# A change to a kernel

A Trainium2 kernel in raw Bass. Each change is traced through the code before it is run; then its result is given, and at the end why.

## The inputs

From the reference program:

~~~python
kernel_name = 'mk_adj_preln_d2_adj_r2_819f32'
~~~

The reference program's inputs, by name, type and shape:

~~~text
x: float32 [3327, 256]
adj: float32 [3327, 3327]
L0_gnn_W1: float32 [256, 64]
L0_gnn_W2: float32 [64, 64]
L0_gnn_W3: float32 [256, 64]
L0_gnn_U1: float32 [2, 256, 256]
L0_gnn_U2: float32 [2, 256, 256]
L0_gnn_U3: float32 [2, 256, 256]
L0_gnn_gamma: float32 [256]
L0_gnn_beta: float32 [256]
L1_gnn_weight: float32 [256, 256]
L1_gnn_bias: float32 [256]
L1_gnn_node_w: float32 [256, 1]
L1_gnn_edge_w: float32 [256, 256]
~~~

## The kernel

This version passes the check below. Parts that the changes do not touch are left out, as marked.

~~~python
from contextlib import ExitStack
import numpy as np
import concourse.bass as bass
from concourse import mybir
ALU = mybir.AluOpType
ACT = mybir.ActivationFunctionType
F32 = mybir.dt.float32
F16 = mybir.dt.float16
BF16 = mybir.dt.bfloat16
I8 = mybir.dt.int8
AX = mybir.AxisListType
P = 128
N = 3327
NT = -(-N // P)
# ... lines 15 to 21 left out
NPAIR = NT // 2
# ... lines 23 to 103 left out
def phase_h(nc, sem_in, psum, sb_in, env):
# ... lines 105 to 110 left out
    with ExitStack() as c:
# ... lines 112 to 122 left out
        S = {n: sem("h_" + n) for n in (
            "ident_in", "w12_in", "wk_in", "own_dve", "own_pool", "moments", "roots_ready", "consts", "h_ready", "w12_done", "w12_ready",
# ... lines 125 to 143 left out
        def _(pool):
            own = Own(pool, S["own_pool"])
            def inverse_roots(i):
                k = slice(BATCH[i], BATCH[i + 1])
                pool.wait_ge(S["moments"], BATCH[i + 1])
# ... lines 149 to 169 left out
        def _(dve):
            own = Own(dve, S["own_dve"])
            def statistics(i):
# ... lines 173 to 175 left out
                for t in range(BATCH[i], BATCH[i + 1]):
                    nc.vector.bn_aggr(mv[:, t], stat[:, t]).then_inc(S["moments"], 1)
# ... lines 178 to 193 left out
        def _(act):
            def positive(t):
                batch = next(i for i in range(NB) if BATCH[i + 1] > t)
                act.wait_ge(S["roots_ready"], batch + 1)
                nc.scalar.activation(hb[:, t, 0:D], xs[:, t], ACT.Relu, scale=inv[:, t:t + 1], bias=nmr[:, t:t + 1]).then_inc(S["h_ready"], 1)
            def columns(t):
                act.wait_ge(S["xt_done"], t + 1)
                if t >= 2:
                    act.wait_ge(S["qk_done"], t - 1)
                nc.scalar.activation(xT[:, t % 2], psX[t % 3][:, 0:D].rearrange("p (c n) -> p c n", c=KC), ACT.Copy).then_inc(S["xt_ready"], 1)
            def high_parts(t):
                act.wait_ge(S["qk_done"], t + 1)
                nc.scalar.activation(kh2[:, t * P:(t + 1) * P], psK[t % 4][:, 0:P], ACT.Copy).then_inc(S["k_high"], 1)
                if t >= 4:
                    act.wait_ge(S["qk_low"], t - 3)
                    act.wait_ge(S["q_kept"], t - 3)
                nc.scalar.activation(q16[:, t % 4, :], psK[t % 4][:, P:2 * P], ACT.Copy).then_inc(S["q_high"], 1)
# ... lines 211 to 214 left out
            for t in range(NT + 3):
                if t < NT:
                    positive(t)
                if 1 <= t <= NT:
                    columns(t - 1)
                if t >= 3:
                    high_parts(t - 3)
        @block.tensor
        def _(pe):
            def turn(t):
                pe.wait_ge(S["h_ready"], t + 1)
                if t >= 3:
                    pe.wait_ge(S["xt_ready"], t - 2)
                for k in range(KC):
                    last = nc.tensor.transpose(psX[t % 3][:, k * P:(k + 1) * P], hb[:, t, k * P:(k + 1) * P], ident[:])
                last.then_inc(S["xt_done"], 1)
            def project(t):
                pe.wait_ge(S["xt_ready"], t + 1)
                if t >= 4:
                    pe.wait_ge(S["qk_low"], t - 3)
                for n, w in enumerate((wk2, wq2)):
                    for k in range(KC):
                        last = nc.tensor.matmul(psK[t % 4][:, n * P:(n + 1) * P], w[:, k, :], xT[:, t % 2, k, :], start=(k == 0), stop=(k == KC - 1))
                last.then_inc(S["qk_done"], 1)
# ... lines 239 to 243 left out
            for t in range(NT + 2):
                if t < NT:
                    turn(t)
# ... lines 247 to 249 left out
                if t >= 2:
                    project(t - 2)
# ... lines 252 to 266 left out
def layer_step(nc, sem_in, psum, sb_in, s, qk, s_op, a_op, env):
# ... lines 268 to 282 left out
    for g in range(TRIPLES):
        USES += [("quad", NGRP * (3 * g + r) + q) for r in roles(g) for q in range(NGRP)]
        if s == 0:
            USES += [(kind, 3 * g + r) for r in roles(g) for kind in ("turn", "su", "zu", "qk")]
    PLACE = {use: v for v, use in enumerate(USES)}
    with ExitStack() as c:
# ... lines 289 to 303 left out
        S = {n: sem(tag + n) for n in (
            "lg_done", "lg_free", "nb_ready", "exp_done", "w_ready", "rk_ready", "tr_done", "ev_done", "ax_done",
            "acc_free", "slab_used", "sa_free", "rows_zero", "rates", "a_eval", "a_begun", "a_base", "a_over", "a_sgn", "a_fac", "a_mid",
            "weights")}
# ... lines 308 to 342 left out
        def _(sp):
            def strips(i):
# ... lines 345 to 353 left out
                elif p == 0:
# ... lines 355 to 382 left out
        def _(act):
# ... lines 384 to 439 left out
            def columns(t):
                act.wait_ge(S["turned"], t + 1)
                if t >= 1:
                    act.wait_ge(S["qk_done"], t)
                    act.wait_ge(S["xt_stored"], 16 * t)
                nc.scalar.activation(xT[:], bank_of("turn", t).rearrange("p (c n) -> p c n", n=P), ACT.Copy).then_inc(S["xt_ready"], 1)
# ... lines 446 to 466 left out
            def high_parts(t):
                act.wait_ge(S["qk_done"], t + 1)
                nc.scalar.activation(kh1[:, t * P:(t + 1) * P], bank_of("qk", t)[:, 0:P], ACT.Copy).then_inc(S["k_high"], 1)
                if t >= 1:
                    act.wait_ge(S["qk_low"], t)
                    act.wait_ge(S["q_kept"], t)
                nc.scalar.activation(q16[:], bank_of("qk", t)[:, P:2 * P], ACT.Copy).then_inc(S["q_high"], 1)
            def fill(g, b):
# ... lines 475 to 486 left out
                if s == 0 and g >= 1:
                    for r in roles(g - 1):
                        t, after = 3 * (g - 1) + r, b - TURN - STRIDE * r
                        if after == 1:
                            columns(t)
# ... lines 492 to 498 left out
                        if after == 5:
                            send_attended(t)
                            high_parts(t)
# ... lines 502 to 667 left out
        def _(pe):
# ... lines 669 to 705 left out
            def claim(kind, i):
                v = PLACE[kind, i]
                if v >= 2:
# ... lines 709 to 711 left out
                    if old == "turn":
# ... lines 713 to 740 left out
            def turn(t):
                pe.wait_ge(S["sa_free"], t + 1)
                pe.wait_ge(S["acc_free"], t + 1)
                bank = claim("turn", t)
                for k in range(KC):
                    nc.tensor.transpose(bank[:, k * P:(k + 1) * P], sx_out[:, t % RSX, k * P:(k + 1) * P], ident[:])
                for k in range(KC):
                    ins = nc.tensor.transpose(bank[:, (KC + k) * P:(KC + k + 1) * P], xa_out[:, t % RXA, k * P:(k + 1) * P], ident[:])
                ins.then_inc(S["turned"], 1)
# ... lines 750 to 762 left out
            def project(t):
                bank = claim("qk", t)
                for n, w in enumerate((wk2, wq2)):
                    for k in range(KC):
                        ins = nc.tensor.matmul(bank[:, n * P:(n + 1) * P], w[:, k, :], xT[:, KC + k, :], start=(k == 0), stop=(k == KC - 1))
                ins.then_inc(S["qk_done"], 1)
# ... lines 769 to 771 left out
            for g in range(TRIPLES + 1):
                for b in range(BEATS):
                    if g >= 1:
# ... lines 775 to 780 left out
                        if s == 0:
                            for r in roles(g - 1):
                                t, after = 3 * (g - 1) + r, b - TURN - STRIDE * r
                                if after == 0:
                                    turn(t)
# ... lines 786 to 788 left out
                                    mix_attended(t)
                                if after == 4:
                                    project(t)
                    if g + 1 < TRIPLES:
                        loads = len(roles(g + 1))
                        for n in due(b, 34 - 9 * loads, 34, NCH * loads):
                            logits(3 * NCH * (g + 1) + n)
                    if g < TRIPLES:
                        first = 12 if s == 1 and g == 0 else 3
                        for i in due(b, first, BEATS - 1, NPIECE * len(roles(g))):
                            sweep(3 * NPIECE * g + i)
def flat(ap):
    return ap.rearrange("p a d -> p (a d)")
def phase_mid(nc, sem_in, psum, sb_in, env):
    ident, zu_d, x1_d = env["ident"], env["zu_d"], env["x1_d"]
    sx_d, xa_d, rinv, cinv = (env[n] for n in ("sx_d", "xa_d", "rinv", "cinv"))
    hth, htl, sup, natt_in = (env[n] for n in ("hth", "htl", "sup", "natt_in"))
    LAG = 3
    RING = 8
    CELLS = 3
    psH, psR = psum[0:4], psum[4:8]
    with ExitStack() as c:
        sb = sb_in(c)
        sem, cleared = sem_in(c)
        wt = sb("m_wt", [P, KC, D], F32)
        ew = sb("m_ew", [P, KC, D], F32)
        nw = sb("m_nw", [P, KC, 1], F32)
        gam = sb("m_gam", [P, D], F32)
        bet = sb("m_bet", [P, D], F32)
        tin = sb("m_tin", [P, RING, 5, D], F32)
        y = sb("m_y", [P, 4, D], F32)
        x1 = sb("m_x1", [P, 6, D], F32)
        h2 = sb("m_h2", [P, 4, D], F32)
        hT = sb("m_hT", [P, 4, KC, P], F32)
        stat = sb("m_stat", [P, 4, 6], F32)
        mv = sb("m_mv", [P, CELLS, 4, 2], F32)
        ve, inv, cor, nmr = (sb("m_" + n, [P, CELLS, 4], F32) for n in ("ve", "inv", "cor", "nmr"))
        power = sb("m_power", [P, 4], F32)
        t_in = [sem(f"m_tin{i}") for i in range(RING)]
        x1_stored = [sem(f"m_x1_stored{i}") for i in range(6)]
        S = {n: sem("m_" + n) for n in (
            "norm_in", "weights", "own_dve", "own_pool", "cell_clear", "moments", "roots_ready", "sum_ready", "y_ready", "x1_ready", "h2_ready",
            "ht_done", "ht_ready", "pr_done", "hi_ready", "pr_taken")}
        c.callback(cleared)
        block = c.enter_context(nc.Block())
        @block.sync
        def _(sp):
            def w2d(ap):
                return ap.rearrange("(c p) n -> p c n", p=P)
            def load(t):
                u = t % RING
                sp.dma_start(tin[:, u, 0:2, :].rearrange("p a d -> p (a d)"), sx_d[t]).then_inc(t_in[u], 16)
                sp.dma_start(tin[:, u, 2, :], xa_d[t]).then_inc(t_in[u], 16)
                sp.dma_start(tin[:, u, 3, :], zu_d[t, :, 0:D]).then_inc(t_in[u], 16)
                sp.dma_start(tin[:, u, 4, :], env["x"][:, t, :]).then_inc(t_in[u], 16)
            load(0)
            load(1)
            sp.dma_start(gam[:], env["gamma"]).then_inc(S["norm_in"], 16)
            sp.dma_start(bet[:], env["beta"]).then_inc(S["norm_in"], 16)
            for t in range(2, RING):
                load(t)
            sp.dma_start(ew[:], w2d(env["edge_w"])).then_inc(S["weights"], 16)
            sp.dma_start(wt[:], w2d(env["weight"])).then_inc(S["weights"], 16)
            sp.dma_start(nw[:, :, 0], env["node_w"]).then_inc(S["weights"], 16)
            for t in range(NT):
                sp.wait_ge(S["x1_ready"], t + 1)
                sp.dma_start(x1_d[:, t, :], x1[:, t % 6]).then_inc(x1_stored[t % 6], 16)
                if t + RING < NT:
                    load(t + RING)
            for u in range(6):
                sp.wait_ge(x1_stored[u], 16 * len(range(u, NT, 6)))
        @block.gpsimd
        def _(pool):
            own = Own(pool, S["own_pool"])
            def side_sums(t):
                u = t % RING
                pool.wait_ge(t_in[u], 64 * (t // RING + 1))
                nc.gpsimd.tensor_tensor(tin[:, u, 3], tin[:, u, 3], tin[:, u, 2], ALU.add).then_inc(S["sum_ready"], 1)
                if t == 0:
                    pool.wait_ge(S["norm_in"], 32)
                nc.gpsimd.tensor_tensor(tin[:, u, 4], tin[:, u, 4], bet[:], ALU.add).then_inc(S["sum_ready"], 1)
            def inverse_roots(i):
                k = i % CELLS
                pool.wait_ge(S["moments"], 4 * (i + 1))
                if i >= CELLS:
                    pool.wait_ge(S["h2_ready"], 2 * (i - CELLS))
                r, v, w = inv[:, k], ve[:, k], cor[:, k]
                own.link(nc.gpsimd.tensor_scalar(v, mv[:, k, :, 1], EPS, None, ALU.add))
                own.link(nc.gpsimd.tensor_tensor(r, v, power[:], ALU.pow))
                for _ in range(2):
                    own.link(nc.gpsimd.tensor_tensor(w, r, r, ALU.mult))
                    own.link(nc.gpsimd.tensor_tensor(w, w, v, ALU.mult))
                    own.link(nc.gpsimd.tensor_scalar(w, w, -0.5, 1.5, ALU.mult, ALU.add))
                    own.link(nc.gpsimd.tensor_tensor(r, r, w, ALU.mult))
                own.link(nc.gpsimd.tensor_tensor(nmr[:, k], mv[:, k, :, 0], r, ALU.mult))
                nc.gpsimd.tensor_scalar(nmr[:, k], nmr[:, k], -1.0, None, ALU.mult).then_inc(S["roots_ready"], 1)
            nc.gpsimd.memset(mv[:], 1.0).then_inc(S["cell_clear"], 1)
            own.link(nc.gpsimd.memset(power[:], -0.5))
            for t in range(4):
                side_sums(t)
            for i in range(NPAIR + 1):
                inverse_roots(i)
                for t in (2 * i + 4, 2 * i + 5):
                    if t < NT:
                        side_sums(t)
        @block.vector
        def _(dve):
            own = Own(dve, S["own_dve"])
            def add_up(t):
                u, k = t % 4, t % RING
                dve.wait_ge(t_in[k], 64 * (t // RING + 1))
                dve.wait_ge(S["sum_ready"], 2 * t + 1)
                own.link(nc.vector.scalar_tensor_tensor(out=y[:, u], in0=tin[:, k, 0], scalar=rinv[:, t:t + 1], in1=tin[:, k, 3],
                                                        op0=ALU.mult, op1=ALU.add))
                nc.vector.scalar_tensor_tensor(out=y[:, u], in0=tin[:, k, 1], scalar=cinv[:, t:t + 1], in1=y[:, u],
                                               op0=ALU.mult, op1=ALU.add).then_inc(S["y_ready"], 1)
            def statistics(v, m, w):
                for k in range(2):
                    own.link(nc.vector.bn_stats(stat[:, w + k], v[:, m + k]))
            def moments(i, w):
                for k in range(2):
                    nc.vector.bn_aggr(mv[:, i % CELLS, w + k], stat[:, w + k]).then_inc(S["moments"], 1)
            def skip_moments(w):
                for k in range(2):
                    dve.sem_inc(S["moments"], 1)
            def normalize(t):
                i, k = divmod(t, 2)
                u, m, cell = t % 4, t % 6, i % CELLS
                own.link(nc.vector.scalar_tensor_tensor(out=y[:, u], in0=y[:, u], scalar=mv[:, cell, k, 0:1], in1=gam[:],
                                                        op0=ALU.subtract, op1=ALU.mult))
                dve.wait_ge(S["sum_ready"], 2 * t + 2)
                if t >= 6:
                    dve.wait_ge(x1_stored[m], 16 * (t // 6))
                    dve.wait_ge(S["h2_ready"], t - 5)
                nc.vector.scalar_tensor_tensor(out=x1[:, m], in0=y[:, u], scalar=inv[:, cell, k:k + 1], in1=tin[:, t % RING, 4],
                                               op0=ALU.mult, op1=ALU.add).then_inc(S["x1_ready"], 1)
            def low_parts(t):
                cols = slice(t * P, (t + 1) * P)
                dve.wait_ge(S["hi_ready"], 2 * (t + 1))
                nc.vector.tensor_tensor(htl[:, :, cols], psR[t % 4][:, 0:D].rearrange("p (c n) -> p c n", c=KC), hth[:, :, cols], ALU.subtract)
                nc.vector.tensor_tensor(sup[:, t, D:2 * D], psR[t % 4][:, D:2 * D], sup[:, t, 0:D], ALU.subtract)
                nc.vector.tensor_copy(natt_in[:, t:t + 1], psH[t % 4][:, D:D + 1]).then_inc(S["pr_taken"], 1)
            dve.wait_ge(S["norm_in"], 32)
            dve.wait_ge(S["cell_clear"], 1)
            for i in range(NPAIR + LAG):
                if i >= LAG:
                    for k in range(2):
                        low_parts(2 * (i - LAG) + k)
                if i < NPAIR:
                    for k in range(2):
                        add_up(2 * i + k)
                    dve.wait_ge(S["y_ready"], 2 * (i + 1))
                    statistics(y, 2 * i % 4, 0)
                    moments(i, 0)
                elif i == NPAIR:
                    skip_moments(0)
                if 1 <= i <= NPAIR:
                    dve.wait_ge(S["roots_ready"], i)
                    for k in range(2):
                        normalize(2 * (i - 1) + k)
                    dve.wait_ge(S["x1_ready"], 2 * i)
                    statistics(x1, 2 * (i - 1) % 6, 2)
                    moments(i, 2)
                elif i == 0:
                    skip_moments(2)
        @block.scalar
        def _(act):
            def positive(t):
                i, k = divmod(t, 2)
                cell = (i + 1) % CELLS
                act.wait_ge(S["roots_ready"], i + 2)
                if t >= 4:
                    act.wait_ge(S["ht_done"], t - 3)
                nc.scalar.activation(h2[:, t % 4], x1[:, t % 6], ACT.Relu, scale=inv[:, cell, 2 + k:3 + k],
                                     bias=nmr[:, cell, 2 + k:3 + k]).then_inc(S["h2_ready"], 1)
            def columns(t):
                act.wait_ge(S["ht_done"], t + 1)
                if t >= 4:
                    act.wait_ge(S["pr_done"], t - 3)
                nc.scalar.activation(hT[:, t % 4], psH[t % 4][:, 0:D].rearrange("p (c n) -> p c n", c=KC), ACT.Copy).then_inc(S["ht_ready"], 1)
            def high_parts(t):
                cols = slice(t * P, (t + 1) * P)
# ... lines 971 to 986 stand in the diff
                pe.wait_ge(S["h2_ready"], t + 1)
                if t >= 4:
                    pe.wait_ge(S["pr_taken"], t - 3)
                for k in range(KC):
                    last = nc.tensor.transpose(psH[t % 4][:, k * P:(k + 1) * P], h2[:, t % 4, k * P:(k + 1) * P], ident[:])
                last.then_inc(S["ht_done"], 1)
            def project(t):
                if t == 0:
                    pe.wait_ge(S["weights"], 48)
                if t >= 4:
                    pe.wait_ge(S["pr_taken"], t - 3)
                pe.wait_ge(S["ht_ready"], t + 1)
                for d in range(KC):
                    for k in range(KC):
                        nc.tensor.matmul(psR[t % 4][:, d * P:(d + 1) * P], ew[:, k, d * P:(d + 1) * P], hT[:, t % 4, k, :], start=(k == 0), stop=(k == KC - 1))
                for k in range(KC):
                    nc.tensor.matmul(psR[t % 4][:, D:2 * D], hT[:, t % 4, k, :], wt[:, k, :], start=(k == 0), stop=(k == KC - 1))
# ... lines 1004 to 1014 stand in the diff
    psL, psT, psA = psum[0:2], psum[2:6], psum[6:8]
    AHEAD = 2
    with ExitStack() as c:
        sb = sb_in(c)
        sem, cleared = sem_in(c)
        em = sb("e_rows", [P, 3, NPAD], F32)
        adj = sb("e_adj", [P, 3, NPAD], F32)
        pen = sb("e_pen", [P, 2, NPAD], BF16)
        identb = sb("e_identb", [P, P], BF16)
        wh = sb("e_wh", [P, 4, CH], F16)
        wl = sb("e_wl", [P, 4, CH], F16)
        xr = sb("e_xr", [P, 2, D], F32)
        bias = sb("e_bias", [P, D], F32)
        o = sb("e_out", [P, 2, D], F32)
        mx = sb("e_mx", [P, 3, NCH], F32)
        nb, den = (sb("e_" + n, [P, 3], F32) for n in ("nb", "den"))
        fac = sb("e_fac", [P, 2], F32)
        natt = sb("e_natt", [P, NT], F32)
        col = sb("e_col", [P, 6], F32)
        na = {n: sem("e_node_" + n) for n in ("cut", "top", "all_top", "shift", "exps", "total", "inverse", "done")}
        S = {n: sem("e_" + n) for n in (
            "bias_in", "lg_done", "lg_free", "nb_ready", "exp_done", "w_ready", "tr_done", "hi_done", "lo_done",
            "ax_done", "fac_ready", "xr_ready", "out_ready", "zero", "identb", "pen_ready")}
        adj_in = [sem(f"e_adj_in{i}") for i in range(3)]
        xr_in, stored = ([sem(f"e_{n}{i}") for i in range(2)] for n in ("xr_in", "stored"))
        c.callback(cleared)
        block = c.enter_context(nc.Block())
        @block.sync
        def _(sp):
            sp.dma_start(bias[:], env["bias"]).then_inc(S["bias_in"], 16)
            for t in range(3):
                sp.dma_start(adj[:, t], adjR[t]).then_inc(adj_in[t], 16)
            for t in range(2):
                sp.dma_start(xr[:, t], x1_d[:, t, :]).then_inc(xr_in[t], 16)
            for t in range(NT):
                if t + 3 < NT:
                    sp.wait_ge(S["w_ready"], t + 1)
                    sp.dma_start(adj[:, t % 3], adjR[t + 3]).then_inc(adj_in[t % 3], 16)
                sp.wait_ge(S["out_ready"], t + 1)
                sp.dma_start(out[:, t, :], o[:, t % 2]).then_inc(stored[t % 2], 16)
                if t + 2 < NT:
                    sp.dma_start(xr[:, t % 2], x1_d[:, t + 2, :]).then_inc(xr_in[t % 2], 16)
            for u in range(2):
                sp.wait_ge(stored[u], 16 * (NT // 2))
        @block.gpsimd
        def _(pool):
            nc.gpsimd.affine_select(out=natt[:], in_=natt_in[:], pattern=[[-P, NT]], base=N - 1, channel_multiplier=-1,
                                    compare_op=ALU.is_ge, fill=-3e38).then_inc(na["cut"], 1)
            pool.wait_ge(na["top"], 1)
            nc.gpsimd.partition_all_reduce(col[:, 1:2], col[:, 0:1], P, bass.bass_isa.ReduceOp.max).then_inc(na["all_top"], 1)
            pool.wait_ge(na["exps"], 1)
            nc.gpsimd.partition_all_reduce(col[:, 4:5], col[:, 3:4], P, bass.bass_isa.ReduceOp.add).then_inc(na["total"], 1)
            for t in range(NT):
                pool.wait_ge(adj_in[t % 3], 16 * (t // 3 + 1))
                pool.wait_ge(S["exp_done"], t + 1)
                nc.gpsimd.tensor_tensor(em[:, t % 3], em[:, t % 3], adj[:, t % 3], ALU.mult).then_inc(S["w_ready"], 1)
        @block.scalar
        def _(act):
            def exponent(t):
                act.wait_ge(S["nb_ready"], t + 1)
                nc.scalar.activation(em[:, t % 3, 0:N], em[:, t % 3, 0:N], ACT.Exp, bias=nb[:, t % 3:t % 3 + 1],
                                     accum_out=den[:, t % 3:t % 3 + 1]).then_inc(S["exp_done"], 1)
            act.wait_ge(na["shift"], 1)
            nc.scalar.activation(natt[:], natt[:], ACT.Exp, bias=col[:, 2:3], accum_out=col[:, 3:4]).then_inc(na["exps"], 1)
            act.wait_ge(S["zero"], 1)
            exponent(0)
            for t in range(NT):
                for q in range(NGRP):
                    n = NGRP * t + q
                    w = P * len(group_blocks(q))
                    act.wait_ge(S["tr_done"], n + 1)
                    if n >= 4:
                        act.wait_ge(S["ax_done"], n - 3)
                    nc.scalar.activation(wh[:, n % 4, 0:w], psT[n % 4][:, 0:w], ACT.Copy).then_inc(S["hi_done"], 1)
                    if q == 1 and t + 1 < NT:
                        exponent(t + 1)
        @block.vector
        def _(dve):
            def penalty(t):
                dve.wait_ge(adj_in[t % 3], 16 * (t // 3 + 1))
# ... lines 1095 to 1236 left out
~~~

## The check

Each version is built for the chip and then run in the instruction-level simulator with its race detector on. The run must end, and the outputs must be finite and agree with the reference within bounds. A version can fail by a data race, a semaphore race, a deadlock, NaN or inf, wrong values, a read of memory that it has not written, or a refusal by the build. The simulator fills memory that was never written with NaN and refuses most reads of bytes that still belong to an earlier tile. The race detector takes semaphore waits and drains, with what follows from them, as order. Queue order serves between TensorE's matmuls and transposes, except in the row-tile case below; on another engine it does not order a compute instruction's write after an earlier compute instruction's read, whatever the distance. It also counts as data races, when nothing orders them, two engines on one PSUM bank and 32-partition quadrant, reads included; two matmuls from different row tiles of one tiling mode into one bank and quadrant; and two Pool instructions in which different Q7 cores both read or both write the same 16 partitions, the cores being counted from each operand's start partition. A wait on an engine's compute instruction covers its earlier compute instructions. Most reads of SBUF or PSUM bytes last written under another tensor's name are refused, padding included.

## Change 1, to the kernel above

~~~diff
--- before.py
+++ after.py
@@ -971,16 +971,13 @@
                 act.wait_ge(S["pr_done"], t + 1)
                 nc.scalar.activation(hth[:, :, cols], psR[t % 4][:, 0:D].rearrange("p (c n) -> p c n", c=KC), ACT.Copy).then_inc(S["hi_ready"], 1)
                 nc.scalar.activation(sup[:, t, 0:D], psR[t % 4][:, D:2 * D], ACT.Copy).then_inc(S["hi_ready"], 1)
-            for i in range(NPAIR + 1):
-                if i < NPAIR:
-                    for k in range(2):
-                        positive(2 * i + k)
-                if i >= 1:
-                    for k in range(2):
-                        high_parts(2 * (i - 1) + k)
-                if i < NPAIR:
-                    for k in range(2):
-                        columns(2 * i + k)
+            for i in range(NPAIR):
+                for k in range(2):
+                    positive(2 * i + k)
+                for k in range(2):
+                    columns(2 * i + k)
+                for k in range(2):
+                    high_parts(2 * i + k)
         @block.tensor
         def _(pe):
             def turn(t):
@@ -1004,11 +1001,11 @@
                 for k in range(KC):
                     last = nc.tensor.matmul(psH[t % 4][:, D:D + 1], hT[:, t % 4, k, :], nw[:, k, :], start=(k == 0), stop=(k == KC - 1))
                 last.then_inc(S["pr_done"], 1)
-            for t in range(NT):
-                turn(t)
-                if t >= 1:
-                    project(t - 1)
-            project(NT - 1)
+            for i in range(NPAIR):
+                for k in range(2):
+                    turn(2 * i + k)
+                for k in range(2):
+                    project(2 * i + k)
 def phase_edges(nc, sem_in, psum, sb_in, env):
     ident, adjR, x1_d, out = env["ident"], env["adjR"], env["x1_d"], env["out"]
     hth, htl, sup, natt_in = (env[n] for n in ("hth", "htl", "sup", "natt_in"))
~~~

### Trace

1. The diff, hunk by hunk.
 - Hunk 1, scalar queue of `phase_mid`: the old trip `i` issued `positive` for pair i, `high_parts` for pair i-1, `columns` for pair i, over NPAIR + 1 trips. The new trip issues `positive`, `columns`, `high_parts`, all for pair i, over NPAIR trips. Touched: `h2`, `hT`, `hth`, `sup`, reads of `x1`, `psH`, `psR`; semaphores `roots_ready`, `ht_done`, `pr_done`, `h2_ready`, `ht_ready`, `hi_ready`.
 - Hunk 2, tensor queue: the old order was turn(t), project(t-1). The new order is turn(2i), turn(2i+1), project(2i), project(2i+1). Touched: `psH[t % 4]`, `psR[t % 4]`; semaphores `h2_ready`, `pr_taken`, `ht_ready`, `ht_done`, `pr_done`.
 - No function body, wait threshold, buffer or shape changes.

2. Counts. N = 3327 gives NT = 26 and NPAIR = 13. Each of `positive`, `columns`, `high_parts`, `turn` and `project` runs for t = 0..25 once, in rising t, before and after. So `h2_ready`, `ht_done`, `ht_ready` and `pr_done` end at 26 and `hi_ready` at 52, and each count still means "tiles up to t". Each of these semaphores has one incrementing engine, so a threshold is met only by the increments of that tile and its predecessors. No semaphore race comes from the reorder.

3. First trip, is there a cycle between ACT and PE? ACT: `positive(0)`, `positive(1)` wait `act.wait_ge(S["roots_ready"], i + 2)` = 2. Pool's `inverse_roots(1)` supplies it after `moments` reaches 8, which DVE trips 0 and 1 supply (4 each, the skips included). Neither DVE trip has `low_parts`, as LAG = 3. PE: turn(0) and turn(1) need `h2_ready` 1 and 2, both issued. ACT `columns(0)`, `columns(1)` need `ht_done` 1 and 2, both issued by PE before any project. PE project(0) and project(1) need `weights` 48 and `ht_ready` 1 and 2, given. ACT `high_parts(0)`, `high_parts(1)` need `pr_done` 1 and 2, given. The exchange ends. Had PE kept turn(0), project(0), turn(1) it would also have worked; the pair order needs both `positive` calls first, which ACT issues first.

4. Middle trip, i = 6 (t = 12, 13), with the DVE loop included. `positive(12)` needs `roots_ready` 8, thus `moments` 32, thus DVE trips 0..7. DVE trip 7 starts with `low_parts` for pair 4, waiting `hi_ready` 2(9+1) = 20, which ACT trip 4 issues in the new order. That is earlier than before. DVE trip 7's `normalize(12)`, `normalize(13)` wait `h2_ready` 7 and 8, that is pair 3 at the latest. Pool's `inverse_roots(7)` waits `h2_ready` 8. All lie behind ACT trip 6.
 PE turn(13) waits `pr_taken` 10, meaning tiles 0..9, pairs up to 4: exactly what DVE trip 7 gives at its start, before the moments that `positive(12)` needed. Project(13) has the same threshold. So the serial chain positive, turn, columns, project, high_parts waits only on DVE trips up to i+1, and those wait only on ACT trips up to i-2. No cycle.

5. Does finishing pair i before `positive` of pair i+1 block DVE? DVE trip i+2 needs `hi_ready` for pair i-1 and `h2_ready` for pair i-2 at most. Both come from ACT trips before i. DVE can run ahead, so the reduced overlap costs time only.

6. Last trips. `positive(25)` needs `roots_ready` 14. Pool runs `range(NPAIR + 1)`, 14 trips, the last needing `moments` 56 and `h2_ready` 20. DVE trips 0..13 give 56, with `skip_moments(0)` at trip 13 and `skip_moments(2)` at trip 0. DVE trip 13 takes `low_parts` for pair 10, and trips 14 and 15 take pairs 11 and 12, needing `hi_ready` 48 and 52. ACT trips 11 and 12 provide them. The dropped fourteenth ACT trip held only `high_parts` for pair 12, now inside trip 12. The dropped `project(NT - 1)` is now the second project of trip 12. Nothing is lost.

7. `psH` banks. Turn(t) writes bank t % 4 columns 0:D; who used it last? Tile t-4: `columns(t-4)` read it, project(t-4) wrote column D, DVE's `tensor_copy(natt_in...)` read it. Turn waits `pr_taken` t-3, incremented by that copy, the last of three DVE reads. The copy followed `hi_ready`, which followed `pr_done`, and project(t-4) waited `ht_ready` t-3. All three are closed. Could two turns in a row overlap a reader? Tiles 12 and 13 use banks 0 and 1; tiles 10 and 11, perhaps still read by DVE, hold 2 and 3. Distinct banks. For project(t) against `columns(t)` in the same bank, `pe.wait_ge(S["ht_ready"], t + 1)` orders them. Could project(12) touch bank 1 while ACT reads it in `columns(13)`? It writes `psH[0]`, so no.

8. `psR` banks. Project(t) writes bank t % 4 after `pr_taken` t-3, so DVE and, through `hi_ready`, ACT are finished with tile t-4. ACT reads tile t after `pr_done` t+1, carried by project's last matmul; the Trainium skill, in its TensorE page, states that matmuls complete in program order, so the whole bank is written. Can ACT and DVE read one bank together? DVE waits `hi_ready` 2(t+1), both ACT reads of tile t. During `high_parts(13)`, DVE may read tile 12: banks 1 and 0. That closes the bank conflict, which the skill's PSUM page counts for read against read also.

9. Accumulation. Does the interleave open two groups in one bank? Each project runs its k loops to `stop` within one body, and between turn(t) and project(t) only the neighbour's transposes in another bank come. The later `start` in `psH[t % 4]` for column D clears bits, not data, and ACT has already consumed the transposes. Values are unchanged.

10. SBUF rings. `h2[:, t % 4]`: `positive(t)` waits `ht_done` t-3, so turn(t-4), its reader, has finished. `hT[:, t % 4]`: `columns(t)` waits `pr_done` t-3, covering project(t-4). The waits sit in the functions and move with them. `hth` and `sup` are written in separate columns or rows per tile and read by DVE after `hi_ready`.

11. Six-slot and three-cell rings. `x1[:, t % 6]` is rewritten by DVE after `h2_ready` t-5, meaning `positive(t-6)` read it. `inv` and `nmr` cell i % 3 is rewritten after `h2_ready` 2(i-3); its last ACT readers are pair i-4, tiles 2i-8 and 2i-7, so 2i-6 increments cover them. Does any of these lean on the old place of `high_parts`? `h2_ready` counts only `positive`, so none does.

12. Weighing. No operand or allocation is new, so the build has nothing new to refuse, and no read precedes its writer. The riskiest access is turn(2i+1) ahead of project(2i), writing `psH[(2i+1) % 4]`; `pe.wait_ge(S["pr_taken"], t - 3)` closes it for data, and DVE trip i+1 supplies that count before `positive` of pair i, which closes it for deadlock. The forecast is a pass, with less overlap than before.

Verdict before the run: it passes the check (chance of passing: 96 in 100).

### Result

The version failed with a semaphore race.

~~~text
SemaphoreRace: DVE (I-23886) increments semaphore 242:m_moments from 52 to 53 and is not ordered after Pool (I-23294)'s wait for it >= 52, which can be met by DVE (I-23876) (incremented it to 51), DVE (I-23877) (incremented it to 52) and also by DVE (I-23876) (incremented it to 51) and this update: on hardware the wait may pass after either.
~~~

## Trying a fix

The message sets Pool's wait for `moments` >= 52, that of `inverse_roots(12)`, against DVE's increment 52 to 53. The latter is the first `dve.sem_inc` of `skip_moments(0)` in trip 13; 51 and 52 come from the `bn_aggr` calls of `moments(12, 2)`. A `sem_inc` runs on the sequencer and does not wait for those calls to finish, so it can stand in for one. Before the change, `low_parts(20)` waited for `hi_ready` 42, issued in ACT trip 11 after `positive(22)` had seen `roots_ready` 13, hence after Pool's wait. Hunk 1 moves `high_parts(20)` to trip 10, behind `roots_ready` 12 only. The repair must order the skip after Pool's wait; DVE's own wait for `roots_ready` 13 stands just too late, so it belongs before the skip.

~~~diff
--- before.py
+++ after.py
@@ -942,4 +942,5 @@
                     moments(i, 0)
                 elif i == NPAIR:
+                    dve.wait_ge(S["roots_ready"], i)
                     skip_moments(0)
                 if 1 <= i <= NPAIR:
~~~

At trip 13 the added wait asks for 13 roots, which `inverse_roots(12)` supplies only after its wait for 52, so both skips follow that wait. No cycle arises: that call needs `moments` 52 and `h2_ready` 18, both independent of trip 13. The fourteenth root still needs 56, so its increment follows the new wait. `skip_moments(2)` in trip 0 is counted by the wait for 4. A hidden second race is the remaining, small risk. Chance of passing: 93 in 100.

The patched version passed the check.

The run confirms that ordering the skip after Pool's wait lets the whole check pass; the patched version was not run on a chip. This cures the fault: `roots_ready` 13 can come only once 52 has been waited for. Almost nothing is given up, since DVE's next statement already waited for the same count, and both reordered loops stay. `skip_moments(2)` in trip 0 needs no mending: the wait for 4 counts both of its increments. The sentence that the repair must order the skip after Pool's wait is too strict: ordering it after the completion increments to 51 and 52, which that wait counts, would also be safe (not run).

## Why change 1 failed

The Trainium skill's PSUM page decides it: a sequencer's semaphore operation waits for earlier instructions to be dispatched, not completed. Before the change, the late `hi_ready` of pair 10 ordered the skip after Pool's wait, though no line asked for that order.

A chip is exposed too: Pool may, for example, read `mv[:, 0, 3]` stale, giving tile 23 wrong roots (not run).

The trace in hindsight. Step 2 dismissed semaphore races after listing only the semaphores incremented by ACT and PE; `moments` was left out. Its ground, one incrementing engine, would not have sufficed: `dve.sem_inc(S["moments"], 1)` runs on DVE's sequencer and `bn_aggr` on its datapath.

Step 6 met the place, "DVE trips 0..13 give 56, with `skip_moments(0)` at trip 13", but only counted totals and never asked whether a skip could replace a missing `bn_aggr`. Step 4 noted that `hi_ready` now comes "earlier than before" without asking what the lateness had ordered.

Step 5's "the reduced overlap costs time only" is false: an order was lost too. Tracing `low_parts(21)` back through `high_parts(21)` in both orders shows it. Step 12's "no read precedes its writer" falls as well: Pool's read of `mv[:, 0, 3]` may come before the last `bn_aggr` of trip 12 has written it.

Step 9's "only the neighbour's transposes in another bank come" is false for an odd tile: project(2i) also comes between turn(2i+1) and project(2i+1). It writes only the neighbour's banks, so the step's conclusion holds.

The deadlock and bank checks in steps 3, 4, 7 and 8 stand, except for step 3's aside "Had PE kept turn(0), project(0), turn(1)". That was not the old order, which put turn(2) before project(1). Kept beside the new ACT order, the old one would deadlock: turn(2) needs `positive(2)`, issued after `high_parts(1)`, which needs project(1).

To carry over. When a change lets one engine's signals come earlier, trace which increments they had indirectly placed after another engine's wait. Where a bare `sem_inc` shares a semaphore with completion increments, check that it cannot stand in for one still in flight.
